# A change to a kernel

A Trainium2 kernel in raw Bass. Each change is traced through the code before it is run; then its result is given, and at the end why.

## The kernel

This version passes the check below. Parts that the changes do not touch are left out, as marked.

~~~python
from contextlib import ExitStack, contextmanager
import concourse.bass as bass
from concourse import mybir
F32 = mybir.dt.float32
F32R = mybir.dt.float32r
BF16 = mybir.dt.bfloat16
ALU = mybir.AluOpType
ACT = mybir.ActivationFunctionType
AX = mybir.AxisListType
P = 128
BATCH, SEQ, HID = 4, 1024, 256
TOKENS = BATCH * SEQ
TILES = TOKENS // P
KT = HID // P
CHUNK = 512
CHUNKS = TOKENS // CHUNK
TPC = CHUNK // P
HEADS, D = 16, 16
KV_HEADS = 8
QK_HEADS = HEADS + KV_HEADS
SHARE = -2.0 * (HEADS // KV_HEADS) / D
RF = D // 2
POS_TILES = SEQ // P
# ... lines 24 to 34 left out
WU = 2 * MID
WE = KT * WU + 2 * HID
WT = 2 * KT * P + HID
W0 = HID + 2 * KV_HEADS * D + E0
SLOTS0, SLOTS1 = TOKENS * TOP0 // P + E0 - 1, TOKENS * TOP1 // P + E1 - 1
EMPTY = [-(-s // TILES) for s in (SLOTS0, SLOTS1)]
GH = 4
# ... lines 42 to 51 stand in the diff
    if shared is not None:
        yield shared
        return
    with ExitStack() as ctx:
        ctx.callback(nc.all_engine_barrier)
        with nc.Block() as block:
            yield ctx, block
def new_semaphore(nc, ctx, name):
# ... lines 60 to 62 left out
class Steps:
    def __init__(self, eng, sem):
        self.eng, self.sem, self.n, self.base = eng, sem, 0, 0
    def link(self, ins):
        self.n += 1
        ins.then_inc(self.sem, 1)
        self.eng.wait_ge(self.sem, self.base + self.n)
def three_passes(pe, out, w_hi, w_lo, x_hi, x_lo, kt, first=True, last=True, check=False):
    n = 0
    for k in range(kt):
        for w, x in ((w_hi, x_hi), (w_hi, x_lo), (w_lo, x_hi)):
            ins = pe.matmul(out, w(k), x(k), start=first and n == 0, stop=last and n == 3 * kt - 1,
                            skip_group_check=check)
            n += 1
    return ins
def tile_statistics(nc, ctx, tag, x_sb, mean_rstd):
    stats = ctx.enter_context(nc.sbuf_tensor(f"{tag}_stats", [P, 2, 6], F32))
    stats_step, aggr_step = new_semaphore(nc, ctx, f"{tag}_stats_step"), new_semaphore(nc, ctx, f"{tag}_aggr_step")
    def count(dve, t):
# ... lines 82 to 85 left out
def standardise(nc, tag, mean_rstd, statistics, load=None, shared=None):
    LOADS = TILES // 4
    with phase(nc, shared) as (ctx, block):
        def sem(name):
            return new_semaphore(nc, ctx, f"{tag}_{name}")
        count, aggr_step = statistics(ctx)
# ... lines 92 to 99 left out
        def _(dve):
# ... lines 101 to 104 left out
            dve.wait_ge(aggr_step, TILES)
# ... lines 106 to 114 left out
def split_weights(nc, tag, pairs, loads, scale=(), shared=None):
    with phase(nc, shared) as (ctx, block):
        w_in = new_semaphore(nc, ctx, f"{tag}_w_in")
        hi_done = new_semaphore(nc, ctx, f"{tag}_hi_done")
        lo_done = new_semaphore(nc, ctx, f"{tag}_lo_done")
        scaled = new_semaphore(nc, ctx, f"{tag}_scaled")
        @block.sync
        def _(sp):
            for dst, src in loads:
                sp.dma_start(dst, src).then_inc(w_in, 16)
        @block.vector
        def _(dve):
            dve.wait_ge(w_in, 16 * len(loads))
            for dst, src, factor in scale:
                dve.tensor_scalar(dst, src, factor, None, ALU.mult).then_inc(scaled, 1)
            if scale:
                dve.wait_ge(scaled, len(scale))
            for raw, hi, lo in pairs:
                dve.tensor_copy(hi, raw).then_inc(hi_done, 1)
            for n, (raw, hi, lo) in enumerate(pairs):
                dve.wait_ge(hi_done, n + 1)
# ... lines 136 to 142 stand in the diff
    def step(n):
# ... lines 144 to 157 stand in the diff
    return not (isinstance(t, int) and t < n)
def tile_of(ap, t):
    return ap[:, bass.ds(t, 1), :].rearrange("p a n -> p (a n)")
def first_attention(nc, x_sb, rows, mean_rstd, xs_dram, logits, w_all, bias, cos, sin, rblk, ident, o_dram, shared=None):
    NQ, NQK = HEADS * D, QK_HEADS * D
    NE = E0
    with phase(nc, shared) as (ctx, block):
        def sem(name):
            return new_semaphore(nc, ctx, f"fa_{name}")
        def sb(name, shape, dt=F32):
            return ctx.enter_context(nc.sbuf_tensor(f"fa_{name}", shape, dt))
        def ps(name, shape, n):
            return [ctx.enter_context(nc.psum_tensor(f"fa_{name}{i}", shape, F32)) for i in range(n)]
# ... lines 171 to 173 left out
        qk, rot_a, rot_b, rot, sq, rotT = (sb(x, [P, 2, NQK]) for x in ("qk", "rot_a", "rot_b", "rot", "sq", "rotT"))
        v = sb("v", [P, TILES, KV_HEADS * D])
        n2, inv = sb("n2", [P, POS_TILES, QK_HEADS]), sb("inv", [P, POS_TILES, QK_HEADS])
        p_sb = sb("p_sb", [P, POS_TILES, QK_HEADS, RF])
        turns, whole = (sb(x, [P, 2, QK_HEADS, RF]) for x in ("turns", "whole"))
        apart = sb("apart", [P, 2, HEADS, KV_HEADS, RF])
        weighed = sb("weighed", [P, 2, KV_HEADS, NQ])
        ones = sb("ones", [2, P], F32R)
        b_hi, b_lo, b_two = sb("b_hi", [2, W0], F32R), sb("b_lo", [2, W0]), sb("b_two", [2, W0], F32R)
# ... lines 183 to 190 stand in the diff
             "xn_done", "xT_done", "hi_done", "lo_done", "qk_done", "qk_out", "v_done", "v_out", "logits_out", "bias_part", "rot_parts",
             "rot_done", "sq_done", "n2_done", "norm_done", "norm_part", "inv_done", "rotT_done", "rotT_out", "p_done", "p_out", "turns_part", "turns_done",
             "apart_done", "sine_done", "sines_done", "A_done", "centred", "weighed_done", "sums_done", "out_done", "ones_done"))
        kept, stored, emptied = [sem("kept0"), sem("kept1")], [sem("stored0"), sem("stored1")], sem("emptied")
        @block.sync
        def _(sp):
            sp.wait_ge(ones_done, 2)
            def keep(t, i, b):
                sp.wait_ge(xn_done, t + 1)
                sp.dma_start(tile_of(rows, t), xn[:, i % 2, :]).then_inc(kept[i % 2], 16)
# ... lines 201 to 204 left out
            def store(t, i, b):
                seq = sp.snap(b) if not isinstance(b, int) else b
                sp.wait_ge(out_done, t + 1)
                sp.dma_start(o_dram[bass.ds(seq, 1), :, i * P:(i + 1) * P, :].rearrange("b h s d -> s (b h) d"),
                             out[:, i % 2, :].rearrange("p (h d) -> p h d", d=D)).then_inc(stored[i % 2], 16)
            in_steps(sp, (0, empty), (1, keep), (13, store), first=16)
            sp.wait_ge(emptied, 32 * TILES)
            for i in range(2):
                sp.wait_ge(kept[i], 8 * TILES)
                sp.wait_ge(stored[i], 8 * TILES)
        @block.vector
        def _(dve):
            def normalise(t, i, b):
# ... lines 218 to 220 left out
                dve.tensor_scalar(xn[:, i % 2, :], tile_of(x_sb, t), mean_rstd[:, bass.ds(t, 1), 0],
                                  mean_rstd[:, bass.ds(t, 1), 1], ALU.subtract, ALU.mult).then_inc(xn_done, 1)
# ... lines 223 to 271 left out
            def weigh(t, i, b):
# ... lines 273 to 278 left out
                dve.tensor_tensor(weighed[:, i % 2, :, :].rearrange("p g (h d) -> p g h d", d=D), a4, v4, ALU.mult)                   .then_inc(weighed_done, 1)
# ... lines 280 to 287 left out
        def _(act):
            def high_half(t, i, b):
# ... lines 290 to 292 left out
                act.activation(st_hi[:, i % 2, :], psT[i % 2][:, 0:HID], ACT.Copy).then_inc(hi_done, 1)
            def keep_logits(t, i, b):
                act.wait_ge(v_done, t + 1)
                act.activation(tile_of(logits, t), psV[:, KV_HEADS * D:KV_HEADS * D + NE], ACT.Copy).then_inc(logits_out, 1)
            def take_qkv(t, i, b):
# ... lines 298 to 307 stand in the diff
            def keep_rotT(t, i, b):
                act.wait_ge(rotT_done, t + 1)
                if late(t, 2):
                    act.wait_ge(p_done, t - 1)
                act.activation(rotT[:, i % 2, :], psR[:, 0:NQK], ACT.Copy).then_inc(rotT_out, 1)
            def keep_p(t, i, b):
                act.wait_ge(p_done, t + 1)
                if late(t, POS_TILES):
                    act.wait_ge(turns_done, t - (POS_TILES - 1))
                act.activation(p_sb[:, i, :, :].rearrange("p h f -> p (h f)"), psP[:, 0:QK_HEADS * RF], ACT.Copy).then_inc(p_out, 1)
            def norm(t, i, b):
                if i % BATCHED == BATCHED - 1:
                    some = slice(i - BATCHED + 1, i + 1)
                    act.wait_ge(n2_done, t + 1)
                    if late(t, POS_TILES):
                        act.wait_ge(turns_done, t - (POS_TILES - 1))
# ... lines 324 to 328 left out
            def squares(t, i, b):
                s = apart[:, i % 2, :, :, :]
                act.wait_ge(sine_done, t + 1)
                act.activation(s, s, ACT.Square).then_inc(sines_done, 1)
            def take_out(t, i, b):
# ... lines 334 to 340 stand in the diff
        def _(pool):
            def rotate(t, i, b):
                pool.wait_ge(qk_out, t + 1)
                if late(t, 2):
                    pool.wait_ge(rotT_done, t - 1)
                q3, a3, b3 = (x[:, i % 2, :].rearrange("p (h d) -> p h d", d=D) for x in (qk, rot_a, rot_b))
# ... lines 347 to 355 left out
            pool.memset(ones[:].bitcast(F32), 1.0).then_inc(ones_done, 1)
            pool.memset(blank[:, :], 0.0).then_inc(ones_done, 1)
            in_steps(pool, (1, rotate), first=16)
        @block.tensor
        def _(pe):
            def transpose(t, i, b):
                pe.wait_ge(xn_done, t + 1)
                if late(t, 2):
                    pe.wait_ge(lo_done, t - 1)
                for k in range(KT):
                    ins = pe.transpose(psT[i % 2][:, k * P:(k + 1) * P], xn[:, i % 2, k * P:(k + 1) * P], ident[:])
                ins.then_inc(xT_done, 1)
# ... lines 368 to 377 stand in the diff
                three_passes(pe, psV[:, 0:W0 - NQK], *x, lambda k: w_all[0][:, k, NQK:], lambda k: w_all[1][:, k, NQK:], KT, last=False)
                pe.matmul(psV[:, 0:W0 - NQK], ones[:], b_two[:, NQK:], start=False, stop=True).then_inc(v_done, 1)
            def transpose_rotated(t, i, b):
                pe.wait_ge(rot_done, t + 1)
                if late(t, 1):
# ... lines 383 to 386 left out
            def random_projection(t, i, b):
# ... lines 388 to 390 left out
                for k in range(NQK // P):
                    ins = pe.matmul(psP[:, k * 64:(k + 1) * 64], rotT[:, i % 2, k * P:(k + 1) * P], rblk[:],
                                    start=k == 0, stop=True, skip_group_check=True)
                ins.then_inc(p_done, 1)
            pe.wait_ge(bias_part, 4)
# ... lines 396 to 405 stand in the diff
    BUFS = 4
    QK_LAG = 5
    assert BUFS == TPC == QK_TILES
    NV = HID + RW1
    with phase(nc, shared) as (ctx, block):
        def sem(name):
            return new_semaphore(nc, ctx, f"ps_{name}")
        def sb(name, shape, dt=F32):
            return ctx.enter_context(nc.sbuf_tensor(f"ps_{name}", shape, dt))
        def ps(name, shape, n):
            return [ctx.enter_context(nc.psum_tensor(f"ps_{name}{i}", shape, F32)) for i in range(n)]
# ... lines 417 to 420 left out
        psT, psV, psK = ps("psT", [P, HID], 2), ps("psV", [P, CHUNK], 2), ps("psK", [P, CHUNK], BUFS)
        xn_done, xT_done, hi_done, lo_done, kept, v_done, v_out, logits_out, pads_done, qk_done, qkhi_out, qklo_out = (
# ... lines 423 to 429 left out
        def _(dve):
            def normalise(t, i, b):
# ... lines 432 to 434 left out
                dve.tensor_scalar(xn[:, i % 2, :], tile_of(x_sb, t), mean_rstd[:, bass.ds(t, 1), 0],
                                  mean_rstd[:, bass.ds(t, 1), 1], ALU.subtract, ALU.mult).then_inc(xn_done, 1)
# ... lines 437 to 443 left out
            def values(t, i, b):
# ... lines 445 to 497 left out
            def transpose(t, i, b):
                pe.wait_ge(xn_done, t + 1)
                if late(t, 2):
                    pe.wait_ge(lo_done, t - 1)
                for k in range(KT):
                    ins = pe.transpose(psT[i % 2][:, k * P:(k + 1) * P], xn[:, i % 2, k * P:(k + 1) * P], ident[:])
                ins.then_inc(xT_done, 1)
# ... lines 505 to 523 left out
        def _(sp):
# ... lines 525 to 530 left out
            def store_qk(k, i, b):
                m = i % BUFS
                side, rows = m // KT, bass.ds(m % KT * P, P)
                first = i // TPC * CHUNK
                sp.wait_ge(qklo_out, k + 1)
                for half, st in enumerate((qk_hi, qk_lo)):
                    dst = qk_dram[half, side].rearrange("(b g) r n -> b (g r) n", g=GROUPS)[bass.ds(b, 1), rows, first:first + CHUNK]
# ... lines 538 to 547 left out
def route(nc, tag, logits, E, TOP, guard, NT, before, every, tile_ids, pos, wts, te, sig=None, shared=None):
    T = TILES
    with phase(nc, shared) as (ctx, block):
        def sem(name):
            return new_semaphore(nc, ctx, f"{tag}_{name}")
        def sb(name, shape, dt=F32):
            return ctx.enter_context(nc.sbuf_tensor(f"{tag}_{name}", shape, dt))
# ... lines 555 to 558 left out
        need, whole, more, ends, base = (sb(x, [P, E]) for x in ("need", "whole", "more", "ends", "base"))
        pos_f = sb("pos_f", [P, T, TOP])
        owner, owner_f = sb("owner", [1, NT, E]), sb("owner_f", [1, NT])
        psR = ctx.enter_context(nc.psum_tensor(f"{tag}_psR", [P, CHUNK], F32))
        steps, shifted, exp_done, gate_done, cum_done, prefix_done, rank_done, slots_done = (
# ... lines 564 to 661 left out
def sparse_experts(nc, tag, E, NT, te, w_hi, w_lo, xs_dram, ys_dram, ident, shared=None):
    XR, YR = 4, 4
    with phase(nc, shared) as (ctx, block):
        def sem(name):
            return new_semaphore(nc, ctx, f"{tag}_{name}")
        def sb(name, shape, dt=F32):
            return ctx.enter_context(nc.sbuf_tensor(f"{tag}_{name}", shape, dt))
        def ps(name):
            return [ctx.enter_context(nc.psum_tensor(f"{tag}_{name}{i}", [P, CHUNK], F32)) for i in range(2)]
# ... lines 671 to 674 left out
        psT, psU, psH, psY = ps("psT"), ps("psU"), ps("psH"), ps("psY")
# ... lines 676 to 680 left out
        def _(sp):
# ... lines 682 to 687 left out
            def store(t, i, b):
                row = sp.snap(t) if not isinstance(t, int) else t
                sp.wait_ge(y_out, t + 1)
                sp.dma_start(ys_dram.rearrange("(t p) n -> t p n", p=P)[bass.ds(row, 1)].rearrange("a p n -> p (a n)"),
                             ys[:, i % YR, :]).then_inc(stored[i % YR], 16)
            in_steps(sp, (0, load), (XR + 3, store), tiles=NT)
            for i in range(YR):
# ... lines 695 to 700 stand in the diff
                    pe.wait_ge(xlo_done, t - 1)
                for k in range(KT):
# ... lines 703 to 709 stand in the diff
                n = 0
                for k in range(KT):
                    for x, w in ((x_hi, w_hi), (x_hi, w_lo), (x_lo, w_hi)):
                        ins = pe.matmul(psU[i % 2][:, 0:WU], x[:, i % 2, k * P:(k + 1) * P],
                                        w[:, bass.ds(e, 1), k * WU:(k + 1) * WU].rearrange("p a n -> p (a n)"),
# ... lines 715 to 717 left out
            def transpose_h(t, i, b):
                pe.wait_ge(h_done, t + 1)
                if late(t, 2):
                    pe.wait_ge(hlo_done, t - 1)
                for k in range(2):
# ... lines 723 to 729 stand in the diff
                n = 0
                for k in range(2):
                    first = KT * WU + k * HID
                    for x, w in ((h_hi, w_hi), (h_hi, w_lo), (h_lo, w_hi)):
                        ins = pe.matmul(psY[i % 2][:, 0:HID], x[:, i % 2, k * P:(k + 1) * P],
                                        w[0:HALF, bass.ds(e, 1), first:first + HID].rearrange("p a n -> p (a n)"),
# ... lines 736 to 742 stand in the diff
                act.wait_ge(xT_done, t + 1)
                if late(t, 2):
                    act.wait_ge(up_done, t - 1)
                act.activation(x_hi[:, i % 2, :], psT[i % 2][:, 0:HID], ACT.Copy).then_inc(xhi_done, 1)
            def silu(t, i, b):
# ... lines 748 to 751 left out
            def h_high(t, i, b):
# ... lines 753 to 755 left out
                act.activation(h_hi[:, i % 2, :], psH[i % 2][0:HALF, 0:2 * P], ACT.Copy).then_inc(hhi_done, 1)
# ... lines 757 to 783 left out
def gate_first(nc, tag, y_dram, pos, wts, got, x_sb, s_sb, x1_dram, count, shared=None):
    with phase(nc, shared) as (ctx, block):
        def sem(name):
            return new_semaphore(nc, ctx, f"{tag}_{name}")
# ... lines 788 to 832 left out
def shared_and_gate(nc, tag, w_dram, xt_dram, y_dram, pos, wts, got, sig, x_dram, s_dram, out_dram, shared=None):
    NM = MIDS
    with phase(nc, shared) as (ctx, block):
        def sem(name):
            return new_semaphore(nc, ctx, f"{tag}_{name}")
        def sb(name, shape, dt=F32):
            return ctx.enter_context(nc.sbuf_tensor(f"{tag}_{name}", shape, dt))
# ... lines 840 to 848 left out
        psG, psU = ([ctx.enter_context(nc.psum_tensor(f"{tag}_{n}{i}", [P, CHUNK], F32)) for i in range(2)] for n in ("psG", "psU"))
        psY = [ctx.enter_context(nc.psum_tensor(f"{tag}_psY{i}", [P, TPC, HID], F32)) for i in range(2)]
# ... lines 851 to 894 left out
        def _(act):
# ... lines 896 to 910 left out
            def first(t):
# ... lines 912 to 981 left out
        def _(pe):
            def up(g, j):
# ... lines 984 to 995 left out
            def down(g, j):
# ... lines 997 to 1000 left out
                for m in range(TPC):
                    ins = three_passes(pe, psY[g % 2][:, m, :], lambda k: h_hi[:, b, m * P:(m + 1) * P],
                                       lambda k: h_lo[:, b, m * P:(m + 1) * P],
                                       lambda k: w_hi[:, j, 2 * KT * P:WT], lambda k: w_lo[:, j, 2 * KT * P:WT], 1,
                                       first=j == 0 and m % 2 == 0, last=j == NM - 1, check=True)
# ... lines 1006 to 1009 left out
            for n in range(N + 1):
                if n < N:
                    up(*divmod(n, NM))
                if n:
                    down(*divmod(n - 1, NM))
def causal_attention(nc, qk_dram, v_dram, ident, mask_qk, ident_b, m_dram, ao_dram, pos, rows, xs_dram, sent, shared=None):
    SLOTS = 3
    with phase(nc, shared) as (ctx, block):
        def sem(name):
# ... lines 1019 to 1026 stand in the diff
                 for k0, w in [(k, min(CHUNK, (qt + 1) * P - k)) for k in range(0, (qt + 1) * P, CHUNK)]
                 for h0 in range(0, GH, min(CHUNK // w, GH))]
        NU = len(units)
        steps = [(c, kt, max(kt * P - c * CHUNK, 0)) for c in range(SPAN) for kt in range((c + 1) * TPC)]
        NS = len(steps)
        cut_steps = [s for s, (c, kt, _) in enumerate(steps) if kt * P >= c * CHUNK]
# ... lines 1033 to 1042 left out
        OT = sb("OT", [P, CHUNK])
        rsum = sb("rsum", [P, TPC, GH])
        waited = sb("waited", [1, 3])
        o_sb = sb("o_sb", [P, 2, TPC, GH, D])
        psM = [ctx.enter_context(nc.psum_tensor(f"ca_psM{i}", [P, CHUNK], F32)) for i in range(SLOTS)]
# ... lines 1048 to 1061 stand in the diff
            with eng.Fori(0, (ROUNDS - 1) // SLOTS - 1) as i:
                for k in range(1, SLOTS + 1):
                    both(i * SLOTS + k, k % SLOTS, i + k // SLOTS, True)
            for n in range(ROUNDS - SLOTS, ROUNDS - 1):
                both(n, n % SLOTS, n // SLOTS, n + 2 < ROUNDS)
            back(ROUNDS - 1, (ROUNDS - 1) % SLOTS, (ROUNDS - 1) // SLOTS)
        def first(n):
            return isinstance(n, int) and n == 0
        @block.sync
        def _(sp):
            def pull(n, slot):
# ... lines 1073 to 1085 stand in the diff
                sp.wait_ge(mlo_done, n + 1)
# ... lines 1087 to 1102 stand in the diff
                    output(n - 1, SPAN - 1)
                if not last:
                    pull(n + SLOTS - 1, (slot + SLOTS - 1) % SLOTS)
                output(n, 0)
                maxima_rows(n + 1, (slot + 1) % SLOTS)
# ... lines 1108 to 1111 left out
            for n in range(ROUNDS - SLOTS, ROUNDS - 1):
                beside(n, n % SLOTS, n + SLOTS > ROUNDS)
            output(ROUNDS - 2, SPAN - 1)
            for c in range(SPAN):
                output(ROUNDS - 1, c)
# ... lines 1117 to 1130 stand in the diff
                    pool.wait_ge(exp_done, n * (GH * NS) + GH * s + GH)
                    diagonal = PT[:, s % 2, :, off:off + P]
                    pool.tensor_tensor(waited[:, s % 2:s % 2 + 1], waited[:, 2:3], waited[:, 2:3], ALU.mult).then_inc(cut_done, 1)
                    pool.affine_select(out=diagonal, in_=diagonal, compare_op=ALU.is_ge, fill=0.0, base=0,
                                       pattern=[[0, GH], [1, P]], channel_multiplier=-1).then_inc(cut_done, 1)
# ... lines 1136 to 1140 left out
            for s in sent:
                pool.wait_ge(s, 16 * TILES * TOP1 // len(sent))
        @block.vector
        def _(dve):
            def unit(n, slot, u):
                qt, k0, w, h0, nh = units[u]
                dve.wait_ge(unit_done, n * NU + u + 1)
                if u == 0 and not first(n):
                    dve.wait_ge(whole_done, n * 2)
                dst = part[:, k0 // CHUNK, h0:h0 + nh, qt]
                dve.tensor_reduce(dst, psM[(slot * NU + u) % SLOTS][:, 0:nh * w].rearrange("p (h k) -> p h k", h=nh), AX.X, ALU.max)\
                   .then_inc(unit_out, 1)
            def whole(n):
                dve.wait_ge(unit_out, n * NU + NU)
                lower, upper = part[:, 0, :, :], part[:, 1, :, TPC:]
                if not first(n):
                    dve.wait_ge(mT_done, n)
                dve.tensor_copy(maxima[:, :, 0:TPC], lower[:, :, 0:TPC]).then_inc(whole_done, 1)
                dve.tensor_tensor(maxima[:, :, TPC:], lower[:, :, TPC:], upper, ALU.max).then_inc(whole_done, 1)
                dve.wait_ge(mT_done, n + 1)
# ... lines 1161 to 1208 left out
        def _(act):
            def exps(n):
                for s, (c, kt, off) in enumerate(steps):
                    if s >= 2 or not first(n):
                        act.wait_ge(pv_done, n * NS + s - 1)
                    for h in range(GH):
                        act.wait_ge(s_done, n * (GH * NS) + GH * s + h + 1)
                        act.activation(PT[:, s % 2, h, off:CHUNK], psS[(GH * s + h) % SLOTS][:, off:CHUNK], ACT.Exp)\
                           .then_inc(exp_done, 1)
            rounds(act, lambda n, *_: exps(n), lambda: None, lambda n, *_: exps(n))
        @block.tensor
        def _(pe):
            def unit(n, slot, u):
                qt, k0, w, h0, nh = units[u]
                bank = psM[(slot * NU + u) % SLOTS]
                if u >= SLOTS or not first(n):
# ... lines 1225 to 1232 stand in the diff
                    ins = pe.matmul(bank[:, 0:nh * w].rearrange("p (h k) -> p h k", h=nh)[:, :, w - m:w], ident_b[:, :], mask,
                                    start=False, stop=True, skip_group_check=True)
                ins.then_inc(unit_done, 1)
            def transpose_maxima(n):
                pe.wait_ge(whole_done, n * 2 + 2)
                if not first(n):
                    pe.wait_ge(o_out, (n - 1) * SPAN + 1)
                pe.transpose(psX[0:NR, 0:P], maxima[:, :, :].rearrange("p h t -> p (h t)"), ident[:, :]).then_inc(mT_done, 1)
            def scores(n, slot, s, h):
                c, kt, off = steps[s]
                tile = GH * s + h
                if tile >= SLOTS or not first(n):
                    pe.wait_ge(exp_done, n * (GH * NS) + tile - (SLOTS - 1))
                pe.matmul(psS[tile % SLOTS][:, off:CHUNK], KS[:, slot, h, kt * P:(kt + 1) * P],
                          QS[:, slot, h, c * CHUNK + off:(c + 1) * CHUNK], start=True, stop=True).then_inc(s_done, 1)
            def values(n, slot, s):
                c, kt, off = steps[s]
                if s in cut_steps:
                    pe.wait_ge(cut_done, (n * len(cut_steps) + cut_steps.index(s)) * 2 + 2)
                else:
                    pe.wait_ge(exp_done, n * (GH * NS) + GH * s + GH)
                if kt == 0 and not (first(n) and c == 0):
                    pe.wait_ge(ot_out, n * SPAN + c)
# ... lines 1256 to 1259 left out
                ins.then_inc(pv_done, 1)
            def transpose_out(n, c):
                pe.wait_ge(ot_out, n * SPAN + c + 1)
# ... lines 1263 to 1280 left out
            def both(n, slot, turn, two_ahead):
                pe.wait_ge(m_in[slot], turn * 16 + 16)
                for s in range(NS):
# ... lines 1284 to 1286 left out
                    if s == WHOLE and two_ahead:
                        pe.wait_ge(stack_in[(slot + 2) % SLOTS], (turn + (slot + 2) // SLOTS) * (16 * LOADS) + 16 * LOADS)
# ... lines 1289 to 1305 left out
            def back(n, slot, turn):
                pe.wait_ge(m_in[slot], turn * 16 + 16)
                for s in range(NS):
                    for h in range(GH):
                        scores(n, slot, s, h)
                    if s:
                        values(n, slot, s - 1)
                    if s == last_step[0] + 2:
# ... lines 1314 to 1320 stand in the diff
        def sem(name):
            return new_semaphore(nc, ctx, f"{tag}_{name}")
        def sb(name, shape):
            return ctx.enter_context(nc.sbuf_tensor(f"{tag}_{name}", shape, F32))
        BUFS, RAW = 4, 2
        APART = TILES // E
# ... lines 1327 to 1332 left out
        psT = [ctx.enter_context(nc.psum_tensor(f"{tag}_psT{i}", [P, HID], F32)) for i in range(2)]
        psS = [ctx.enter_context(nc.psum_tensor(f"{tag}_psS{i}", [P, HID], F32)) for i in range(2)]
        oT_done, oT_out, s_done, s_out, hiw_done, low_done = (
            sem(x) for x in ("oT_done", "oT_out", "s_done", "s_out", "hiw_done", "low_done"))
# ... lines 1337 to 1341 left out
        def _(sp):
# ... lines 1343 to 1348 left out
            def weights(t, i, b):
# ... lines 1350 to 1352 left out
                at = sp.snap(e) if not isinstance(e, int) else e
# ... lines 1354 to 1362 left out
            def transpose(t, i, b):
                pe.wait_ge(staged[i % BUFS], (t - i % BUFS) * 4 + 16)
                if late(t, 2):
                    pe.wait_ge(oT_out, t - 1)
                for k in range(KT):
                    ins = pe.transpose(psT[i % 2][:, k * P:(k + 1) * P], o_st[:, i % BUFS, k * P:(k + 1) * P], ident[:])
                ins.then_inc(oT_done, 1)
# ... lines 1370 to 1404 left out
        def _(dve):
            def add_bias(t, i, b):
# ... lines 1407 to 1409 left out
                dst = s_sb[:, i % BUFS, :] if keep is None else tile_of(keep, t)
# ... lines 1411 to 1423 left out
def build(nc, a, out):
# ... lines 1425 to 1430 left out
    qk_dram = dram("qk_scratch", [2, 2, ROUNDS, GH * D, SEQ])
# ... lines 1432 to 1438 left out
    with ExitStack() as top:
        def sb(ctx, name, shape, dt=F32):
            return ctx.enter_context(nc.sbuf_tensor(name, shape, dt))
        ident = sb(top, "ident", [P, P])
        mean_rstd = sb(top, "mean_rstd", [P, TILES, 2])
        logits = sb(top, "logits", [P, TILES, RW1])
        before, every = sb(top, "before", [P, P]), sb(top, "every", [P, P])
# ... lines 1446 to 1448 left out
        te = [sb(top, f"te{n}", [1, s], mybir.dt.int32) for n, s in enumerate((SLOTS0, SLOTS1))]
# ... lines 1450 to 1454 left out
        with ExitStack() as held:
            x_sb = sb(held, "x_sb", [P, TILES, HID])
            with ExitStack() as first:
                s0 = sb(first, "s0", [P, TILES, HID])
                with ExitStack() as c2:
                    xn = sb(c2, "xn0", [P, TILES, HID])
                    with ExitStack() as c3:
                        w_raw = sb(c3, "wqkvr0_raw", [P, KT, W0])
                        w_all = [sb(c3, f"wqkvr0_{half}", [P, KT, W0], F32R) for half in ("hi", "lo")]
# ... lines 1464 to 1476 left out
                    w_hi, w_lo = (c2.enter_context(t) for t in (nc.sbuf_tensor("ffn0_hi", [P, E0, WE], F32R),
# ... lines 1478 to 1518 left out
def masks(nc, ident_b, mask_qk, shared=None):
    with phase(nc, shared) as (ctx, block):
        filled = new_semaphore(nc, ctx, "mk_filled")
# ... lines 1522 to 1533 left out
def kernel(**inputs):
# ... lines 1535 to 1538 left out
    def kmajor(m):
        return np.ascontiguousarray(m.reshape(KT, P, -1).transpose(1, 0, 2))
# ... lines 1541 to 1545 left out
    def in_tiles(gate, up, down):
        pad = MIDS * P - SHARED
        gate, up = (np.concatenate([m, np.zeros((HID, pad), m.dtype)], 1) for m in (gate, up))
        down = np.concatenate([down, np.zeros((pad, HID), down.dtype)], 0)
# ... lines 1550 to 1565 left out
    a["cos"] = np.concatenate([np.cos(angle), np.cos(angle)], -1).astype(np.float32)
    a["sin"] = np.concatenate([-np.sin(angle), np.sin(angle)], -1).astype(np.float32)
    a["before"], a["every"] = np.triu(np.ones((P, P), np.float32), 1), np.ones((P, P), np.float32)
    a["tile_ids"] = np.arange(SLOTS1, dtype=np.float32)
    a["ffn0"] = per_expert(w["L0_ffn_w1"], w["L0_ffn_w2"])
# ... lines 1571 to 1579 stand in the diff
    aps = {k: nc.dram_tensor(f"in_{k}", v.shape, mybir.dt.from_np(v.dtype), kind="ExternalInput").ap() for k, v in a.items()}
    out = nc.dram_tensor("out_0", (BATCH, SEQ, HID), F32, kind="ExternalOutput").ap()
    build(nc, aps, out)
    r = run_bass_kernel_spmd(nc, [{f"in_{k}": v for k, v in a.items()}], core_ids=[0])
    return r.results[0]["out_0"]
~~~

## The check

Each version is built for the chip and then run in the instruction-level simulator with its race detector on. The run must end, and the outputs must be finite and agree with the reference within bounds. A version can fail by a data race, a semaphore race, a deadlock, NaN or inf, wrong values, a read of memory that it has not written, or a refusal by the build. The simulator fills memory that was never written with NaN and refuses most reads of bytes that still belong to an earlier tile.

## Change 1, to the kernel above

~~~diff
--- before.py
+++ after.py
@@ -42,10 +42,9 @@
 GROUPS = HEADS // GH
 STRIP = 32
 QK_TILES = 2 * HID // P
-STACK = 4 * D
-ROWS = STACK + 2
+STACK = P - 2
+APART = 4
 ROUNDS = GROUPS * BATCH
-PADDED = 96
 SPAN = SEQ // CHUNK
 @contextmanager
 def phase(nc, shared=None):
@@ -136,7 +135,7 @@
                 dve.tensor_tensor(lo, raw, hi.bitcast(F32), ALU.subtract).then_inc(lo_done, 1)
             if pairs:
                 dve.wait_ge(lo_done, len(pairs))
-def in_steps(eng, *stages, tiles=TILES, first=None):
+def in_steps(eng, *stages, tiles=TILES, first=None, begin=None):
     most = max(lag for lag, _ in stages)
     first = first or POS_TILES
     assert most <= first and first % POS_TILES == 0
@@ -144,14 +143,20 @@
         for lag, stage in stages:
             if lag <= n < tiles + lag:
                 stage(n - lag, (n - lag) % POS_TILES, (n - lag) // POS_TILES)
+    whole = tiles // POS_TILES
+    if begin:
+        begin(0, first)
     for n in range(first):
         step(n)
-    whole = tiles // POS_TILES
     with eng.Fori(first // POS_TILES, whole) as b:
+        if begin:
+            begin(b * POS_TILES, POS_TILES)
         for i in range(POS_TILES):
             for lag, stage in stages:
                 back = -(-(lag - i) // POS_TILES) if lag > i else 0
                 stage(b * POS_TILES + (i - lag), (i - lag) % POS_TILES, b - back if back else b)
+    if begin:
+        begin(whole * POS_TILES, tiles + most - whole * POS_TILES)
     for n in range(whole * POS_TILES, tiles + most):
         step(n)
 def late(t, n):
@@ -183,8 +188,8 @@
         A = sb("A", [P, 2, HEADS, KV_HEADS])
         out = sb("out", [P, 2, NQ])
         blank = sb("blank", [P, EMPTY[1] * HID])
-        psT, psQ = ps("psT", [P, CHUNK], 2), ps("psQ", [P, CHUNK], 2)
-        psV, psR, psP, psO = (ps(x, [P, CHUNK], 1)[0] for x in ("psV", "psR", "psP", "psO"))
+        psT, psO = ps("psT", [P, CHUNK], 2), ps("psO", [P, CHUNK], 2)
+        psQ, psV, psR, psP = (ps(x, [P, CHUNK], 1)[0] for x in ("psQ", "psV", "psR", "psP"))
         (xn_done, xT_done, hi_done, lo_done, qk_done, qk_out, v_done, v_out, logits_out, bias_part, rot_parts, rot_done, sq_done, n2_done,
          norm_done, norm_part, inv_done, rotT_done, rotT_out, p_done, p_out, turns_part, turns_done, apart_done, sine_done, sines_done, A_done, centred, weighed_done,
          sums_done, out_done, ones_done) = (sem(x) for x in (
@@ -298,10 +303,10 @@
                 act.wait_ge(qk_done, t + 1)
                 if late(t, 2):
                     act.wait_ge(rot_done, t - 1)
-                act.activation(qk[:, i % 2, :], psQ[i % 2][:, 0:NQK], ACT.Copy).then_inc(qk_out, 1)
+                act.activation(qk[:, i % 2, :], psQ[:, 0:NQK], ACT.Copy).then_inc(qk_out, 1)
                 if late(t, 2):
                     act.wait_ge(n2_done, t - 1)
-                act.activation(sq[:, i % 2, :], psQ[i % 2][:, 0:NQK], ACT.Square).then_inc(sq_done, 1)
+                act.activation(sq[:, i % 2, :], psQ[:, 0:NQK], ACT.Square).then_inc(sq_done, 1)
             def take_v(t, i, b):
                 act.wait_ge(v_done, t + 1)
                 act.activation(tile_of(v, t), psV[:, 0:KV_HEADS * D], ACT.Copy).then_inc(v_out, 1)
@@ -334,7 +339,7 @@
                 act.wait_ge(sums_done, t + 1)
                 if late(t, 2):
                     act.wait_ge(stored[i % 2], (t - i % 2) * 8)
-                act.activation(out[:, i % 2, :], psO[:, 0:NQ], ACT.Copy).then_inc(out_done, 1)
+                act.activation(out[:, i % 2, :], psO[i % 2][:, 0:NQ], ACT.Copy).then_inc(out_done, 1)
             in_steps(act, (0, high_half), (1, take_qkv), (9, sines), (1, take_v), (1, keep_logits), (2, keep_rotT), (12, take_out),
                      (9, squares), (3, keep_p), (3, norm), first=16)
         @block.gpsimd
@@ -368,10 +373,11 @@
             def project(t, i, b):
                 pe.wait_ge(lo_done, t + 1)
                 x = [lambda k: st_hi[:, i % 2, k * P:(k + 1) * P], lambda k: st_lo[:, i % 2, k * P:(k + 1) * P]]
-                if late(t, 2):
-                    pe.wait_ge(sq_done, t - 1)
-                three_passes(pe, psQ[i % 2][:, 0:NQK], *x, lambda k: w_all[0][:, k, 0:NQK], lambda k: w_all[1][:, k, 0:NQK], KT, last=False)
-                pe.matmul(psQ[i % 2][:, 0:NQK], ones[:], b_two[:, 0:NQK], start=False, stop=True).then_inc(qk_done, 1)
+                if late(t, 1):
+                    pe.wait_ge(sq_done, t)
+                    pe.wait_ge(qk_out, t)
+                three_passes(pe, psQ[:, 0:NQK], *x, lambda k: w_all[0][:, k, 0:NQK], lambda k: w_all[1][:, k, 0:NQK], KT, last=False)
+                pe.matmul(psQ[:, 0:NQK], ones[:], b_two[:, 0:NQK], start=False, stop=True).then_inc(qk_done, 1)
                 if late(t, 1):
                     pe.wait_ge(v_out, t)
                     pe.wait_ge(logits_out, t)
@@ -396,10 +402,10 @@
             pe.wait_ge(ones_done, 2)
             def sum_groups(t, i, b):
                 pe.wait_ge(weighed_done, t + 1)
-                if late(t, 1):
-                    pe.wait_ge(out_done, t)
+                if late(t, 2):
+                    pe.wait_ge(out_done, t - 1)
                 for g in range(KV_HEADS):
-                    ins = pe.matmul(psO[:, 0:NQ], ident[:], weighed[:, i % 2, g, :], start=g == 0, stop=g == KV_HEADS - 1)
+                    ins = pe.matmul(psO[i % 2][:, 0:NQ], ident[:], weighed[:, i % 2, g, :], start=g == 0, stop=g == KV_HEADS - 1)
                 ins.then_inc(sums_done, 1)
             in_steps(pe, (1, project), (0, transpose), (2, transpose_rotated), (11, sum_groups), (3, random_projection), first=16)
 def project_second(nc, x_sb, mean_rstd, XT_hi, XT_lo, logits, w_qk, w_vr, bias_qk, bias_v, ident, qk_dram, v_dram, xt_dram, shared=None):
@@ -695,6 +701,16 @@
                 sp.wait_ge(stored[i], 16 * len(range(i, NT, YR)))
         @block.tensor
         def _(pe):
+            owners = {}
+            def load_owners(n, count):
+                before = 0 if isinstance(n, int) and n == 0 else 3
+                count = min(count + before, NT - n + before) if isinstance(n, int) else count + before
+                _, values = nc.values_load_multi_w_load_instructions(te[0:1, bass.ds(n - before, count)], (pe.engine,), min_val=0, max_val=E - 1,
+                                                                      skip_runtime_bounds_check_because="a count of ends, cut to E - 1 where it is written")
+                owners.clear()
+                owners.update({j - before: v for j, v in enumerate(values)})
+            def owner(i, lag):
+                return owners[(i + lag) % POS_TILES - lag]
             def transpose(t, i, b):
                 pe.wait_ge(x_in[i % XR], (t - i % XR) * 4 + 16)
                 if late(t, 2):
@@ -703,7 +719,7 @@
                     ins = pe.transpose(psT[i % 2][:, k * P:(k + 1) * P], xs[:, i % XR, k * P:(k + 1) * P], ident[:])
                 ins.then_inc(xT_done, 1)
             def up(t, i, b):
-                e = pe.value_load(te[0:1, bass.ds(t, 1)], min_val=0, max_val=E - 1)
+                e = owner(i, 1)
                 pe.wait_ge(xlo_done, t + 1)
                 if late(t, 2):
                     pe.wait_ge(h_done, t - 1)
@@ -723,7 +739,7 @@
                     ins = pe.transpose(psH[i % 2][0:HALF, k * P:(k + 1) * P], h[:, i % 2, k * HALF:(k + 1) * HALF], ident[:])
                 ins.then_inc(hT_done, 1)
             def down(t, i, b):
-                e = pe.value_load(te[0:1, bass.ds(t, 1)], min_val=0, max_val=E - 1)
+                e = owner(i, 3)
                 pe.wait_ge(hlo_done, t + 1)
                 if late(t, 2):
                     pe.wait_ge(y_out, t - 1)
@@ -736,7 +752,7 @@
                                         start=n == 0, stop=n == 5)
                         n += 1
                 ins.then_inc(down_done, 1)
-            in_steps(pe, (0, transpose), (1, up), (2, transpose_h), (3, down), tiles=NT)
+            in_steps(pe, (0, transpose), (1, up), (2, transpose_h), (3, down), tiles=NT, begin=load_owners)
         @block.scalar
         def _(act):
             def x_high(t, i, b):
@@ -1019,8 +1035,8 @@
             return new_semaphore(nc, ctx, f"ca_{name}")
         def sb(name, shape, dt=F32):
             return ctx.enter_context(nc.sbuf_tensor(f"ca_{name}", shape, dt))
-        QS, KS = sb("QS", [PADDED, SLOTS, GH, SEQ], F32R), sb("KS", [PADDED, SLOTS, GH, SEQ], F32R)
-        zero_rows = sb("zero_rows", [2, CHUNK])
+        QS, KS = sb("QS", [P, SLOTS, GH, SEQ], F32R), sb("KS", [P, SLOTS, GH, SEQ], F32R)
+        one_rows = sb("one_rows", [2, CHUNK])
         VA = sb("VA", [P, SLOTS, POS_TILES, GH * STRIP])
         PT = sb("PT", [P, 2, GH, CHUNK])
         units = [(qt, k0, w, h0, min(CHUNK // w, GH)) for qt in range(POS_TILES)
@@ -1048,14 +1064,14 @@
         psS = [ctx.enter_context(nc.psum_tensor(f"ca_psS{i}", [P, CHUNK], F32)) for i in range(SLOTS)]
         psO = ctx.enter_context(nc.psum_tensor("ca_psO", [P, CHUNK], F32))
         psX = ctx.enter_context(nc.psum_tensor("ca_psX", [P, CHUNK], F32))
-        (ones_done, zeros_done, unit_done, unit_out, whole_done, mT_done, m_neg, mhi_done, mlo_done, s_done, exp_done, cut_done, pv_done,
+        (ones_done, zeros_done, filled, unit_done, unit_out, whole_done, mT_done, m_neg, mhi_done, mlo_done, s_done, exp_done, cut_done, pv_done,
          ot_out, oT_done, sum_done, o_out, m_kept) = (sem(x) for x in (
-             "ones_done", "zeros_done", "unit_done", "unit_out", "whole_done", "mT_done", "m_neg", "mhi_done", "mlo_done",
+             "ones_done", "zeros_done", "filled", "unit_done", "unit_out", "whole_done", "mT_done", "m_neg", "mhi_done", "mlo_done",
              "s_done", "exp_done", "cut_done", "pv_done", "ot_out", "oT_done", "sum_done", "o_out", "m_kept"))
         stack_in = [sem(f"stack_in{i}") for i in range(SLOTS)]
         m_in = [sem(f"m_in{i}") for i in range(SLOTS)]
         ao_stored = [sem("ao_stored0"), sem("ao_stored1")]
-        LOADS = 10
+        LOADS = 5
         def rounds(eng, both, front, back):
             front()
             both(0, 0, 0, True)
@@ -1073,13 +1089,11 @@
                 at = sp.snap(n) if not isinstance(n, int) else n
                 if not (isinstance(n, int) and n < SLOTS):
                     sp.wait_ge(oT_done, (n - SLOTS + 1) * SPAN)
-                for side, dst, order in ((0, QS, (0, 0, 1, 1)), (1, KS, (0, 1, 0, 1))):
-                    for r, half in enumerate(order):
-                        sp.dma_start(dst[r * D:(r + 1) * D, slot, :, :].bitcast(F32),
-                                     qk_dram[half, side, bass.ds(at, 1), :, :].rearrange("a (h r) n -> r (a h) n", h=GH))\
-                            .then_inc(stack_in[slot], 16)
-                sp.dma_start(QS[STACK:ROWS, slot, :, :].rearrange("r h (c n) -> r (h c) n", n=CHUNK).bitcast(F32),
-                             zero_rows[:, :].unsqueeze(1).broadcast_to([2, GH * SPAN, CHUNK])).then_inc(stack_in[slot], 16)
+                rows = qk_dram[:, :, bass.ds(at, 1), :, :].rearrange("c s a (r h) n -> s r c (a h n)", h=GH)
+                for half in range(2):
+                    sp.dma_start(QS[half:P:APART, slot, :, :].rearrange("p h n -> p (h n)").bitcast(F32),
+                                 rows[0, :, half:half + 1, :].broadcast_to([D, 2, GH * SEQ])).then_inc(stack_in[slot], 16)
+                    sp.dma_start(KS[half:P:APART, slot, :, :].rearrange("p h n -> p (h n)").bitcast(F32), rows[1])                        .then_inc(stack_in[slot], 16)
                 sp.dma_start(VA[:, slot, :, :], v_dram[bass.ds(at, 1), :, :, :].rearrange("a t p c -> p (a t) c"))\
                     .then_inc(stack_in[slot], 16)
             def maxima_rows(n, slot):
@@ -1087,16 +1101,21 @@
                 for r, m in enumerate((m_hi, m_lo)):
                     sp.dma_start(m_dram[r], m[:, :].bitcast(F32)).then_inc(m_kept, 16)
                 sp.wait_ge(m_kept, n * 32 + 32)
-                sp.dma_start(QS[STACK:ROWS, slot, :, :].rearrange("r h n -> r (h n)").bitcast(F32),
+                sp.dma_start(QS[STACK:P, slot, :, :].rearrange("r h n -> r (h n)").bitcast(F32),
                              m_dram.rearrange("r m p -> r (m p)")).then_inc(m_in[slot], 16)
             def output(n, c):
                 at = sp.snap(n) if not isinstance(n, int) else n
                 sp.wait_ge(o_out, n * SPAN + c + 1)
                 sp.dma_start(ao_dram[bass.ds(at, 1), c * TPC:(c + 1) * TPC, :, :].rearrange("a t p c -> p (a t) c"),
                              o_sb[:, c, :, :, :].rearrange("p t h d -> p t (h d)")).then_inc(ao_stored[c], 16)
-            sp.wait_ge(zeros_done, 2 + 2 * SLOTS)
-            for n in range(SLOTS - 1):
-                pull(n, n)
+            for n in range(SLOTS):
+                sp.wait_ge(zeros_done, 2 * n + 2)
+                if n < SLOTS - 1:
+                    pull(n, n)
+                if n == 0:
+                    sp.wait_ge(filled, 2)
+                sp.dma_start(KS[STACK:P, n, :, :].rearrange("r h (c n) -> r (h c) n", n=CHUNK).bitcast(F32),
+                             one_rows[:, :].unsqueeze(1).broadcast_to([2, GH * SPAN, CHUNK])).then_inc(ones_done, 16)
             maxima_rows(0, 0)
             def beside(n, slot, last=False):
                 if not first(n):
@@ -1117,14 +1136,12 @@
                 sp.wait_ge(ao_stored[c], 16 * ROUNDS)
         @block.gpsimd
         def _(pool):
-            pool.memset(zero_rows[:, :], 0.0).then_inc(zeros_done, 1)
-            pool.memset(waited[:, :], 0.0).then_inc(zeros_done, 1)
             for slot in range(SLOTS):
-                pool.memset(QS[STACK:PADDED, slot, :, :].bitcast(F32), 0.0).then_inc(zeros_done, 1)
-                pool.memset(KS[STACK:PADDED, slot, :, :].bitcast(F32), 0.0).then_inc(zeros_done, 1)
-            pool.wait_ge(zeros_done, 2 + 2 * SLOTS)
-            for slot in range(SLOTS):
-                pool.memset(KS[STACK:ROWS, slot, :, :].bitcast(F32), 1.0).then_inc(ones_done, 1)
+                for stack in (QS, KS):
+                    pool.memset(stack[:, slot, :, :].bitcast(F32), 0.0).then_inc(zeros_done, 1)
+            pool.memset(one_rows[:, :], 1.0).then_inc(filled, 1)
+            pool.memset(waited[:, :], 0.0).then_inc(filled, 1)
+            pool.wait_ge(filled, 2)
             def cuts(n):
                 for d, s in enumerate(cut_steps):
                     off = steps[s][2]
@@ -1225,8 +1242,8 @@
                     pe.wait_ge(unit_out, n * NU + u - (SLOTS - 1))
                 diag = k0 + w == (qt + 1) * P
                 for h in range(nh):
-                    ins = pe.matmul(bank[:, h * w:(h + 1) * w], QS[:, slot, h0 + h, qt * P:(qt + 1) * P],
-                                    KS[:, slot, h0 + h, k0:k0 + w], start=True, stop=not diag, skip_group_check=True)
+                    ins = pe.matmul(bank[:, h * w:(h + 1) * w], QS[0:STACK, slot, h0 + h, qt * P:(qt + 1) * P],
+                                    KS[0:STACK, slot, h0 + h, k0:k0 + w], start=True, stop=not diag, skip_group_check=True)
                 if diag:
                     m = min(w, 2 * P)
                     mask = mask_qk[:, 2 * P - m:2 * P].unsqueeze(1).broadcast_to([P, nh, m])
@@ -1314,7 +1331,7 @@
                         transpose_out(n, 0)
                 values(n, slot, NS - 1)
                 transpose_out(n, 1)
-            pe.wait_ge(ones_done, SLOTS)
+            pe.wait_ge(ones_done, 16 * SLOTS)
             rounds(pe, both, front, back)
 def project_out(nc, tag, o_tile, keep, s_dram, ident, wo_dram, bo_dram, scale, E, w_dram, w_hi, w_lo, shared=None):
     with phase(nc, shared) as (ctx, block):
@@ -1571,9 +1588,11 @@
     a["ffn1"] = per_expert(w["L1_ffn_expert_gate_up"].transpose(0, 2, 1), w["L1_ffn_expert_down"].transpose(0, 2, 1))
     sgu = w["L1_ffn_shared_gate_up"]
     a["shared1"] = in_tiles(sgu[:SHARED].T, sgu[SHARED:].T, w["L1_ffn_shared_down"].T)
-    a["wqkvr1"] = kmajor(np.concatenate([w["L1_attn_Wq"], w["L1_attn_Wk"], w["L1_attn_Wv"], w["L1_ffn_gate_w"],
+    def interleaved(m):
+        return m.reshape(GROUPS, GH, D, -1).transpose(0, 2, 1, 3).reshape(HID, -1)
+    a["wqkvr1"] = kmajor(np.concatenate([interleaved(w["L1_attn_Wq"]), interleaved(w["L1_attn_Wk"]), w["L1_attn_Wv"], w["L1_ffn_gate_w"],
                                          w["L1_ffn_shared_gate_vec"], np.zeros((1, HID), np.float32)], 0).T)
-    a["bias_qk1"] = np.concatenate([w["L1_attn_bq"], w["L1_attn_bk"]]).reshape(QK_TILES, P).T
+    a["bias_qk1"] = np.concatenate([interleaved(w["L1_attn_bq"]), interleaved(w["L1_attn_bk"])]).reshape(QK_TILES, P).T
     a["bias_v1"] = w["L1_attn_bv"]
     a = {k: np.ascontiguousarray(v) for k, v in a.items()}
     nc = bacc.Bacc("TRN2", target_bir_lowering=False, num_devices=1)
~~~

### Trace

1. Hunks, in order.
 - Constants: `STACK` 64+... becomes 126, `APART = 4`, `ROWS` and `PADDED` go.
 - `in_steps`: a `begin` callback before the prologue, at each loop trip and before the epilogue.
 - `first_attention`: `psQ` goes from two banks to one, `psO` from one to two; waits in `project` and `sum_groups` change, reads in `take_qkv` and `take_out` follow.
 - `sparse_experts`: two `value_load` calls per tile become a batch, `load_owners`, with lookup `owner(i, lag)`.
 - `causal_attention`: QS/KS grow to 128 partitions with rows spread by 4; `zero_rows` becomes `one_rows`; semaphore `filled` is new; `LOADS` 10 to 5; memsets, ones rows, maxima rows and the K extent of `unit` change.
 - Host: `interleaved` reorders the rows of Wq, Wk and their biases.

2. PSUM of `first_attention`. psT 2, psO 2, psQ, psV, psR, psP: 8 banks of 2 KiB, the whole of PSUM, as before. Legal.

3. `psQ` single. `project(t)` writes it after `pe.wait_ge(sq_done, t)` and `pe.wait_ge(qk_out, t)`. ACT increments each once per tile, after the Copy and after the Square. For t = 1 both reach 1 only when tile 0 has been read twice. For t = 9 they need 9, so tile 8 is read. Closed for overwriting and for bank collision.

4. Does the tighter wait deadlock? PE step n starts with `project(n-1)`, which needs `take_qkv(n-2)`, in ACT step n-1. That step first has `high_half(n-1)`, which needs `transpose(n-1)`, issued in PE step n-1. `take_qkv(n-2)` also needs `rot_done` and `n2_done` at n-3, so tile n-4, whose inputs come from `take_qkv(n-4)`. The pool's `rotate(n-4)` needs `rotT_done` for tile n-6, transposed in PE step n-4. All printed dependencies are in earlier PE steps. The DVE stage order is left out, but the tile named is two older than the one awaited.

5. `psO[i % 2]`. `sum_groups(t)` waits `out_done >= t-1`, so tile t-2, the previous user of that bank, was copied. t = 2 needs 1; t = 10 needs 9. POS_TILES is 8, even, so i % 2 equals t % 2. `take_out` reads the same index after `sums_done >= t+1`. The accumulation group keeps its own bank and starts at g == 0. Closed.

6. `owner`, prologue. `begin(0, 8)`: `before` 0, `count` min(8, NT) = 8, keys 0..7. At step n, `up` has i = n-1 and asks key (n % 8) - 1 = n-1; `down` asks n-3. Correct for n = 1..7.

7. `owner`, loop. `begin(b*8, 8)`: n is not an int, so `before` 3, count 11, addresses 8b-3..8b+7, keys -3..7. Body index i with lag 1 gives key i-1, lag 3 gives i-3, so -3..6. The last address is 8*whole-1, under NT. Closed.

8. `owner`, epilogue. n = 8*whole, count = NT - n + 3, keys -3..NT-n-1. Step offset m runs 0..r+2 with r = NT % 8. Does the modulus wrap? At m = 8 `down` asks (8 % 8) - 3 = -3 where key 5 is meant. This needs r >= 6. NT = 32*TOP + E - 1, so r = (E-1) % 8; the values of E are left out. If E is 8 or 16, r = 7 and the last two slots take their down weights from slots 8*whole-3 and 8*whole-2.

9. Does that reach the output? NT is the worst-case slot count: 32*TOP plus E-1, reached only when nearly every expert's last tile holds almost nothing. On average the extra is about E/2. For E = 8 the affected slots are 32*TOP+5 and +6, used only with an extra of 6 or 7 against about 4; for E = 16 they are +13 and +14 against about 8. Slots past the used ones carry no token's position, so wrong weights there are never gathered, and the index stays inside 0..E-1. The suspicion stays as a real defect in the index, but one unlikely to show. For E = 2, 4 or 6 it never occurs.

10. `te` bytes are the same tensor as before, read on the same engine at the same phase. Up to 11 values are live in PE registers; no printed line shows a limit.

11. QS layout. `rows` is [side, r, half, (h n)] with DRAM row r*GH + h. `QS[half:P:APART]` has 32 partitions 4k + half, and the source [16, 2, 4096] walks k = 2r + cc. So partition 8r + 4cc + half holds Q half `half`. KS at the same partition holds K half cc from `rows[1]`. Summing gives hi·hi, hi·lo, lo·hi, lo·lo for each r. The greatest row is 120+4+1 = 125, below STACK = 126. Rows with p % 4 of 2 or 3 are never loaded by `pull`.

12. Does DRAM hold (r h)? `interleaved` turns [GROUPS, GH, D] into [GROUPS, D, GH], so row g*64 + d*4 + h. `store_qk` writes rows in (g r) order without inspecting them. Bias goes through the same reorder to [256, 1], concatenated to 512 and reshaped to [4, 128]. Consistent; V is untouched.

13. DMA shapes. Destination [32, 4096], source [16, 2, 4096]: 131072 elements each, same order. The destination's partitions step only in dim 0, which satisfies the Trainium skill's DMA page (it warns only of partition steps in later dims). The repeat is on the source, which that page allows. No printed check demands equal shapes; this is a residual build risk.

14. Who writes the idle rows? Pool memsets QS and KS in full per slot, two `zeros_done` each. Sync waits `2 * n + 2`: 2, 4, 6 for slots 0, 1, 2, before `pull(n, n)`. Slot 2 is pulled later by the same queue, after 6 was seen. PE reads after `stack_in`, which follows transitively. Closed.

15. Ones rows. `filled` reaches 2 after `one_rows` and `waited`; Sync waits it at n == 0, and Pool does not wait on Sync, so no cycle. Three DMAs of 16 each write `KS[126:128]` after that slot's memset, and PE waits `16 * SLOTS` = 48, the full total. No pull touches 126 or 127 later. `unsqueeze` and `broadcast_to` give [2, 8, 512], matching the destination.

16. The removed zero DMA into QS. `unit` now contracts `QS[0:STACK]` with `KS[0:STACK]`, 126 rows from partition 0, so stale maxima are excluded. `scores` uses 128 rows after `m_in[slot]`. Overwriting them for round n+1 needs round n-2's scores finished: the earlier `pull(n+1)` waited `oT_done >= (n-1)*SPAN` on the same queue. Closed.

17. `LOADS` = 5: two halves times (Q, K) plus VA. The PE wait uses `16 * LOADS` per turn, so 80 matches. SBUF does not grow: the guide says fewer partitions still reserve all 128, and `one_rows` replaces `zero_rows` at equal size.

18. Weighing. Nothing found fails with certainty. The epilogue wrap in step 8 could give wrong values only with E ≡ 0 or 7 modulo 8 and nearly worst-case routing. The riskiest new access is the strided QS/KS load beside the memsets, closed by `sp.wait_ge(zeros_done, 2 * n + 2)`. The forecast is a pass.

Verdict before the run: it passes the check (chance of passing: 77 in 100).

### Result

The version passed the check. It also gave the right result on a Trainium2 chip.

## Why change 1 passed

A near version failed with a data race:

~~~text
PsumBankConflict: PSUM bank conflict (core 0): Activation READ(fa_psO0) and the earlier PE WRITE(fa_psO0) both use PSUM bank 7, partitions 0-31, and nothing orders them: the earlier instruction is PE instruction #270 and engine Activation is only synchronized with PE instructions through #262.
Prior Instruction I-2957 :  PE Matmult out=[dt.float32@fa_psO0_set+256:[[512, 128], [1, 256]]] in=[dt.float32@fa_weighed_set+3840:[[4096, 128], [1, 256]], dt.float32@ident_set:[[128, 128], [1, 128]]] start_tensor_calc=False stop_tensor_calc=True tile_size=(128, 128) tile_position=(0, 0)  update:S[fa_sums_done]++1
[cut]
~~~

From that version to this one (the hunks that bear on the fault; one other is left out):

~~~diff
--- before.py
+++ after.py
@@ -189,6 +189,6 @@
         out = sb("out", [P, 2, NQ])
         blank = sb("blank", [P, EMPTY[1] * HID])
-        psT, psQ = ps("psT", [P, CHUNK], 2), ps("psQ", [P, CHUNK], 2)
-        psV, psR, psP, psO = (ps(x, [P, CHUNK], 1)[0] for x in ("psV", "psR", "psP", "psO"))
+        psT, psO = ps("psT", [P, CHUNK], 2), ps("psO", [P, CHUNK], 2)
+        psQ, psV, psR, psP = (ps(x, [P, CHUNK], 1)[0] for x in ("psQ", "psV", "psR", "psP"))
         (xn_done, xT_done, hi_done, lo_done, qk_done, qk_out, v_done, v_out, logits_out, bias_part, rot_parts, rot_done, sq_done, n2_done,
          norm_done, norm_part, inv_done, rotT_done, rotT_out, p_done, p_out, turns_part, turns_done, apart_done, sine_done, sines_done, A_done, centred, weighed_done,
@@ -340,5 +340,5 @@
                 if late(t, 2):
                     act.wait_ge(stored[i % 2], (t - i % 2) * 8)
-                act.activation(out[:, i % 2, :], psO[:, i % 2 * NQ:i % 2 * NQ + NQ], ACT.Copy).then_inc(out_done, 1)
+                act.activation(out[:, i % 2, :], psO[i % 2][:, 0:NQ], ACT.Copy).then_inc(out_done, 1)
             in_steps(act, (0, high_half), (1, take_qkv), (9, sines), (1, take_v), (1, keep_logits), (2, keep_rotT), (12, take_out),
                      (9, squares), (3, keep_p), (3, norm), first=16)
@@ -374,8 +374,9 @@
                 pe.wait_ge(lo_done, t + 1)
                 x = [lambda k: st_hi[:, i % 2, k * P:(k + 1) * P], lambda k: st_lo[:, i % 2, k * P:(k + 1) * P]]
-                if late(t, 2):
-                    pe.wait_ge(sq_done, t - 1)
-                three_passes(pe, psQ[i % 2][:, 0:NQK], *x, lambda k: w_all[0][:, k, 0:NQK], lambda k: w_all[1][:, k, 0:NQK], KT, last=False)
-                pe.matmul(psQ[i % 2][:, 0:NQK], ones[:], b_two[:, 0:NQK], start=False, stop=True).then_inc(qk_done, 1)
+                if late(t, 1):
+                    pe.wait_ge(sq_done, t)
+                    pe.wait_ge(qk_out, t)
+                three_passes(pe, psQ[:, 0:NQK], *x, lambda k: w_all[0][:, k, 0:NQK], lambda k: w_all[1][:, k, 0:NQK], KT, last=False)
+                pe.matmul(psQ[:, 0:NQK], ones[:], b_two[:, 0:NQK], start=False, stop=True).then_inc(qk_done, 1)
                 if late(t, 1):
                     pe.wait_ge(v_out, t)
@@ -405,5 +406,5 @@
                     pe.wait_ge(out_done, t - 1)
                 for g in range(KV_HEADS):
-                    ins = pe.matmul(psO[:, i % 2 * NQ:i % 2 * NQ + NQ], ident[:], weighed[:, i % 2, g, :], start=g == 0, stop=g == KV_HEADS - 1)
+                    ins = pe.matmul(psO[i % 2][:, 0:NQ], ident[:], weighed[:, i % 2, g, :], start=g == 0, stop=g == KV_HEADS - 1)
                 ins.then_inc(sums_done, 1)
             in_steps(pe, (1, project), (0, transpose), (2, transpose_rotated), (11, sum_groups), (3, random_projection), first=16)
~~~

The easiest place to break is the overlap of `sum_groups(t)` on PE with `take_out(t-1)` on ACT. The relaxed wait `pe.wait_ge(out_done, t - 1)` proves only that tile t-2 was copied out, so tile t-1 may still be under ACT's read. `psO[i % 2][:, 0:NQ]` keeps this right: consecutive tiles use different banks, and tile t returns to the bank of tile t-2.

The near version had the same wait but one `psO` bank, split by `psO[:, i % 2 * NQ:i % 2 * NQ + NQ]`. The halves share no byte. Its message names an Activation read and a PE write of `fa_psO0`, the write at column 256, both in bank 7, with Activation synchronized through PE #262 while the write is #270. The gap of 8 is one tile's `KV_HEADS` matmuls.

The deciding rule is on the Trainium skill's PSUM page, and the message agrees: two engines collide by bank and quadrant, even at disjoint columns.

The second `psO` bank was taken from `psQ`. With psT 2, psO 2, psQ, psV, psR and psP, all 8 banks are used. `pe.wait_ge(sq_done, t)` and `pe.wait_ge(qk_out, t)` make the single `psQ` safe, because both ACT reads of tile t-1 finish before PE writes tile t.

The trace in hindsight. Step 5 decided it, with steps 2 and 3 for the bank given up.

Step 1 is false in "`STACK` 64+... becomes 126": the old value is `4 * D` = 64 with nothing added; `STACK + 2` = 66 was `ROWS`.

Step 4 rested on a left-out DVE stage order, step 10 on an unseen register limit and step 13 on unseen shape checks. The pass settles these for this build. Step 9 guesses at typical routing and at left-out gathers.

Step 8's wrap recounts correctly: `down` asks key -3 instead of 5 when NT % 8 is 6 or 7. The values of E are left out, so whether this version has the fault stays open; nothing printed shows whether the run's routing used those slots.

To carry over. When a change lets PE run one tile further ahead of ACT's PSUM read, check that the two tiles lie in different banks or quadrants, since disjoint columns of one bank and quadrant still collide; then check the waits of whatever buffer gave up its bank.
